# A change to a kernel

A Trainium2 kernel in Tile for eight cores. Each change is traced through the code before it is run; then its result is given, and at the end why.

## The inputs

From the reference program:

~~~python
kernel_name = 'mk_flamingo_gated_d1_seqx_r4_b91f9f'
~~~

The reference program's inputs, by name, type and shape, before any split over the cores:

~~~text
x: bfloat16 [4, 512, 512]
ctx_2048: bfloat16 [4, 512, 512]
mask_Bx1xS2_ff0: bfloat16 [4, 1, 512]
g_xattn: bfloat16 [1]
g_ffn: bfloat16 [1]
L0_ffn_U: bfloat16 [8, 512, 64]
L0_ffn_V: bfloat16 [8, 64, 512]
L0_ffn_W1: bfloat16 [512, 512]
L0_ffn_b1: bfloat16 [512]
L0_ffn_W2: bfloat16 [512, 8]
L0_ffn_b2: bfloat16 [8]
~~~

## The kernel

This version passes the check below.

~~~python
import numpy as np
from concourse import mybir, bass, bass_isa
from concourse.libnrt import (
    PhysicalAddress,
    get_dma_mask_from_physical,
    logical_to_physical_core_id,
)
from concourse.kernels.custom_comms.operand import DstId, remote_transfer
from concourse.masks import make_identity
BF = mybir.dt.bfloat16
F32 = mybir.dt.float32
U16 = mybir.dt.uint16
ALU = mybir.AluOpType
ACT = mybir.ActivationFunctionType
AX = mybir.AxisListType
ET = mybir.EngineType
RED = bass_isa.ReduceOp
GROUPS = [list(range(8))]
P = 128
def input_shard_spec():
    return {
        "x": (("core_a", "core_b"), "hbm", None),
        "ctx_2048": (("core_a", "core_b"), "hbm", None),
        "mask_Bx1xS2_ff0": (("core_a", "core_b"), None, None),
    }
def route(arm, to):
    dst = logical_to_physical_core_id(arm.logical - arm.logical % 8 + to, arm.node_id_4 & 1, trn_type="TRN2")
    pa = PhysicalAddress.from_phys(dst)
    return DstId(rid=pa.rid, pnc=pa.pnc), get_dma_mask_from_physical(arm.pa.phys, dst)
def into_rank0(arm, ranks):
    me = logical_to_physical_core_id(arm.logical - arm.logical % 8, arm.node_id_4 & 1, trn_type="TRN2")
    n = 0
    for r in ranks:
        src = logical_to_physical_core_id(arm.logical - arm.logical % 8 + r, arm.node_id_4 & 1, trn_type="TRN2")
        n += bin(get_dma_mask_from_physical(src, me)).count("1")
    return n
def kernel(tc, ins, outs):
    nc = tc.nc
    x, ctx, mask = ins["x"], ins["ctx_2048"], ins["mask_Bx1xS2_ff0"]
    U, V, W1, W2 = ins["L0_ffn_U"], ins["L0_ffn_V"], ins["L0_ffn_W1"], ins["L0_ffn_W2"]
    b1, b2, g1, g2 = ins["L0_ffn_b1"], ins["L0_ffn_b2"], ins["g_xattn"], ins["g_ffn"]
    out = outs[0]
    with (
        tc.sbuf_pool(name="const", bufs=1) as cp,
        tc.sbuf_pool(name="work", bufs=1) as wp,
        tc.psum_pool(name="pA", bufs=2) as pA,
        tc.psum_pool(name="pB", bufs=2) as pB,
        tc.psum_pool(name="pC", bufs=3) as pC,
        tc.psum_pool(name="pD", bufs=1) as pD,
    ):
        allc = cp.tile([P, 8, 1], F32, name="allc")
        allx = cp.tile([P, 8, 1], F32, name="allx")
        qpeer = cp.tile([P, 2, 512], BF, name="qpeer")
        big = [cp.tile([P, 8, 256], BF, name="big%d" % t) for t in range(4)]
        with (
            tc.collective(
                replica_groups=GROUPS,
                shared_outs=[allc[:], allx[:], qpeer[:]] + [b[:] for b in big],
                sems=12,
            ) as cc,
            tc.manual_schedule(engines={ET.PE, ET.DVE, ET.Activation, ET.Pool, ET.SP}),
        ):
            xs = cp.tile([P, 2, 512], BF, name="xs")
            cs = cp.tile([P, 2, 512], BF, name="cs")
            w1 = cp.tile([P, 4, 512], BF, name="w1")
            w2 = cp.tile([P, 4, 8], BF, name="w2")
            vs = cp.tile([P, 4, 512], BF, name="vs")
            us = cp.tile([P, 4, 8, 64], BF, name="us")
            b1b = cp.tile([P, 512], BF, name="b1b")
            b2b = cp.tile([P, 8], BF, name="b2b")
            gs = cp.tile([P, 2], BF, name="gs")
            mk = cp.tile([P, 512], BF, name="mk")
            nc.sync.dma_start(out=cs[:], in_=ctx[0, :, :].rearrange("(c p) n -> p c n", p=P))
            nc.scalar.dma_start(out=xs[:], in_=x[0, :, :].rearrange("(t p) d -> p t d", p=P))
            nc.sync.dma_start(out=gs[:, 0:1], in_=g1[:].partition_broadcast(P))
            nc.sync.dma_start(out=gs[:, 1:2], in_=g2[:].partition_broadcast(P))
            nc.sync.dma_start(out=mk[:], in_=mask[0, 0, :].partition_broadcast(P))
            nc.sync.dma_start(out=vs[:], in_=V[:, :, :].rearrange("k r d -> (k r) d").rearrange("(c p) d -> p c d", p=P))
            def load_u(c):
                nc.sync.dma_start(out=us[:, c], in_=U[:, c * P:(c + 1) * P, :].rearrange("k p r -> p k r"))
            load_u(0)
            half = nc.tensor.partition_id() % 2
            warm = cp.tile([P, 8], F32, name="warm")
            nc.vector.memset(warm[:], 0.0)
            nc.scalar.activation(warm[:, 0:1], warm[:, 1:2], ACT.Tanh)
            identf = cp.tile([P, P], F32, name="identf")
            make_identity(nc, identf[:])
            ident = cp.tile([P, P], BF, name="ident")
            nc.gpsimd.tensor_copy(ident[:], identf[:])
            mh = cp.tile([P, 4], F32, name="mh")
            nc.vector.memset(mh[:, 0:2], -0.5)
            nc.vector.memset(mh[:, 2:4], 0.5)
            zz = cp.tile([P, 512], BF, name="zz")
            nc.vector.memset(zz[:], 0.0)
            tg = cp.tile([P, 2], F32, name="tg")
            def dummy(n, dep=None):
                d = pB.tile([P, 512], F32, name="B")
                r = zz[:] if dep is None else dep
                for _ in range(n):
                    nc.tensor.matmul(d[:], lhsT=zz[:, 0:P], rhs=r, start=True, stop=True)
            across = pD.tile([P, 2, P], F32, name="dm")
            spare = wp.tile([P, P], F32, name="spare")
            def over_partitions(i, dst, src):
                nc.tensor.transpose(across[:, i, :], src.broadcast_to([P, P]), identf[:])
                return (
                    lambda: nc.vector.tensor_scalar(spare[:], across[:, i, :], 1.0 / 448, 1e-12 / 448, ALU.mult, ALU.max, accum_out=dst),
                    lambda: nc.vector.reciprocal(dst, dst),
                )
            amc = wp.tile([P, 1], F32, name="amc")
            rmc = wp.tile([P, 1], F32, name="rmc")
            st = wp.tile([P, 6], F32, name="st")
            mv = wp.tile([P, 2], F32, name="mv")
            sx1 = wp.tile([P, 1], F32, name="sx1")
            sq1 = wp.tile([P, 1], F32, name="sq1")
            junk = [wp.tile([P, 512], BF, name="junk%d" % t) for t in range(2)]
            ve0 = wp.tile([P, 2], F32, name="ve0")
            rstd = wp.tile([P, 2], F32, name="rstd")
            nm0 = wp.tile([P, 2], F32, name="nm0")
            nb = wp.tile([P, 2], F32, name="nb")
            xn = [wp.tile([P, 512], F32, name="xn%d" % t) for t in range(2)]
            xT = [pA.tile([P, 4, P], F32, name="A") for t in range(2)]
            ax16 = [wp.tile([P, 512], BF, name="ax16%d" % t) for t in range(2)]
            ac16 = wp.tile([P, 2, 512], BF, name="ac16")
            amt = [wp.tile([P, 1], F32, name="amt%d" % t) for t in range(2)]
            rmx = wp.tile([P, 1], F32, name="rmx")
            sc = [wp.tile([P, 1], F32, name="sc%d" % t) for t in range(2)]
            mt = wp.tile([P, 512], F32, name="mt")
            xb = wp.tile([P, 2, 512], F32, name="xb")
            def scale(allt, s, sem, inc):
                cc.wait_inc(sem, inc, acquire=[allt[:]])
                nc.vector.tensor_reduce(s, allt[:].rearrange("p r f -> p (r f)"), AX.X, ALU.min)
            vT = cp.tile([P, 4, 512], BF, name="vT")
            uf = cp.tile([P, 4, 512], BF, name="uf")
            turned = {}
            def v_turn(c):
                if c % 2 == 0:
                    turned["v", c // 2] = pC.tile([P, 8, P], BF, name="C")
                pt = turned["v", c // 2]
                for j in range(4):
                    nc.tensor.transpose(pt[:, c % 2 * 4 + j, :], vs[:, j, c * P:(c + 1) * P], ident[:])
            def v_copy(i):
                nc.scalar.copy(vT[:, 2 * i:2 * i + 2, :], turned["v", i][:].rearrange("p (c j) q -> p c (j q)", c=2))
            def u_turn(j, pool, name):
                if j % 2 == 0:
                    turned["u", j // 2] = pool.tile([P, 4, 2, P], BF, name=name)
                pt = turned["u", j // 2]
                for c in range(4):
                    nc.tensor.transpose(pt[:, c, j % 2, :], us[:, j, :, :].rearrange("p k r -> p (k r)")[:, c * P:(c + 1) * P], ident[:])
            def u_copy(i):
                nc.scalar.copy(uf[:, :, i * 256:i * 256 + 256], turned["u", i][:].rearrange("p c j q -> p c (j q)"))
            ends = wp.tile([P, 2, 2], F32, name="ends")
            scrap = [wp.tile([P, 512], BF, name="scrap%d" % i) for i in range(4)]
            def extreme(t, i):
                lim, op = ((-3.0e38, ALU.max), (3.0e38, ALU.min))[i]
                nc.vector.tensor_scalar(scrap[2 * t + i][:], xs[:, t, :], 1.0, lim, ALU.mult, op, accum_out=ends[:, i, t:t + 1])
            nc.vector.tensor_reduce(amc[:], cs[:], AX.XY, ALU.max, apply_absolute_value=True)
            largest, inverse = over_partitions(0, rmc[:], amc[:])
            dummy(5)
            for c in range(2):
                nc.scalar.activation(ac16[:, c, :], cs[:, c, :], ACT.Abs, scale=16.0)
            nc.scalar.activation(junk[0][:], xs[:, 1, :], ACT.Identity, accum_out=sx1[:])
            nc.gpsimd.tensor_scalar(nm0[:, 1:2], sx1[:], -1.0 / 512, None, ALU.mult)
            nc.scalar.activation(tg[:], gs[:], ACT.Tanh)
            nc.scalar.activation(junk[1][:], xs[:, 1, :], ACT.Square, bias=nm0[:, 1:2], accum_out=sq1[:])
            nc.scalar.activation(mt[:], mk[:], ACT.Identity, scale=tg[:, 0:1])
            nc.vector.bn_stats(st[:], xs[:, 0, :])
            extreme(0, 0)
            nc.vector.bn_aggr(mv[:], st[:])
            nc.gpsimd.tensor_scalar(nm0[:, 0:1], mv[:, 0:1], -1.0, None, ALU.mult)
            nc.gpsimd.tensor_scalar(ve0[:, 0:1], mv[:, 1:2], 1e-5, None, ALU.add)
            largest()
            nc.vector.memset(us[:, 1, 0, 0:1], 0.0)
            nc.vector.tensor_copy(spare[:, 0:1], ac16[:, 1, 0:1])
            inverse()
            inc_c = cc.remote_dma_broadcast_einops(allc[:], rmc[:], remote_sem=cc.sems[0], repeat="R p f -> S p R f")
            for c in range(1, 4):
                load_u(c)
            nc.sync.dma_start(out=w2[:], in_=W2[:, :].rearrange("(c p) k -> p c k", p=P))
            nc.sync.dma_start(out=b1b[:], in_=b1[:].partition_broadcast(P))
            nc.sync.dma_start(out=b2b[:], in_=b2[:].partition_broadcast(P))
            nc.gpsimd.tensor_scalar(ve0[:, 1:2], sq1[:], 1.0 / 512, 1e-5, ALU.mult, ALU.add)
            nc.gpsimd.tensor_tensor(rstd[:], ve0[:], mh[:, 0:2], ALU.pow)
            nc.gpsimd.tensor_tensor(nb[:], nm0[:], rstd[:], ALU.mult)
            extreme(0, 1)
            extreme(1, 0)
            extreme(1, 1)
            v_turn(0)
            v_turn(1)
            nc.gpsimd.tensor_tensor(ends[:], ends[:], rstd[:].unsqueeze(1).broadcast_to([P, 2, 2]), ALU.mult)
            nc.gpsimd.tensor_tensor(ends[:], ends[:], nb[:].unsqueeze(1).broadcast_to([P, 2, 2]), ALU.add)
            CUT, MID, SUB = 576, 320, 768
            qown = wp.tile([P, 2, 512], BF, name="qown")
            qof = qown[:].rearrange("p a b -> p (a b)")
            qt = wp.tile([P, 1024], BF, name="qtc")
            qr = wp.tile([P, 1024], BF, name="qrc")
            cz = wp.tile([P, 1024 - CUT], F32, name="cz")
            qtb = qt[:].bitcast(U16)
            csf = cs[:].rearrange("p a b -> p (a b)")
            scale(allc, sc[1][:], cc.sems[0], inc_c)
            nc.scalar.activation(cz[:], csf[:, CUT:], ACT.Identity, scale=sc[1][:])
            for t in range(2):
                nc.scalar.activation(xn[t][:], xs[:, t, :], ACT.Identity, bias=nb[:, t:t + 1], scale=rstd[:, t:t + 1])
            def ctx_b(lo, hi):
                nc.vector.tensor_scalar(qtb[:, lo:hi], qtb[:, lo:hi], 0x7F80, 0x0040, ALU.bitwise_and, ALU.bitwise_or)
            def ctx_s(lo, hi):
                nc.vector.scalar_tensor_tensor(qr[:, lo:hi], csf[:, lo:hi], sc[1][:], qt[:, lo:hi], ALU.mult, ALU.add)
            def ctx_d(lo, hi):
                nc.vector.tensor_tensor(qof[:, lo:hi], qt[:, lo:hi], qr[:, lo:hi], ALU.subtract)
            nc.vector.tensor_scalar(qt[:], ac16[:].rearrange("p a b -> p (a b)"), sc[1][:], 0.25, ALU.mult, ALU.max)
            ctx_b(CUT, 1024)
            nc.vector.tensor_reduce(amt[0][:], ends[:], AX.XY, ALU.max, apply_absolute_value=True)
            largest, inverse = over_partitions(1, rmx[:], amt[0][:])
            nc.gpsimd.tensor_tensor(qr[:, CUT:], cz[:], qt[:, CUT:], ALU.add)
            ctx_b(0, CUT)
            ctx_s(0, MID)
            largest()
            ctx_d(0, MID)
            inverse()
            inc_x = cc.remote_dma_broadcast_einops(allx[:], rmx[:], remote_sem=cc.sems[1], repeat="R p f -> S p R f")
            nc.gpsimd.tensor_tensor(qof[:, SUB:], qt[:, SUB:], qr[:, SUB:], ALU.subtract)
            ctx_s(MID, CUT)
            ctx_d(CUT, SUB)
            ctx_d(MID, CUT)
            for t in range(2):
                for c in range(4):
                    nc.tensor.transpose(xT[t][:, c, :], xn[t][:, c * P:(c + 1) * P], identf[:])
                nc.scalar.activation(ax16[t][:], xT[t][:].rearrange("p a b -> p (a b)"), ACT.Abs, scale=16.0)
            for c in (2, 3):
                v_turn(c)
            for c in (2, 3):
                u_turn(c, pB, "B")
            for c in (0, 1):
                u_turn(c, pC, "C")
            v_copy(0)
            u_copy(1)
            v_copy(1)
            u_copy(0)
            for arm in tc.SwitchCoreId([ET.Pool], n=256):
                rank = arm.logical % 8
                to, m = route(arm, rank ^ 1)
                cc.remote_dma_fused([
                    remote_transfer(dst_ids=[to], dma_engine_mask=m, remote_sem=cc.sems[2].sem, src=qown[:], dst=qpeer[:])
                ])
            inc_q = 16
            ns = wp.tile([P, 1], F32, name="ns")
            scale(allx, sc[0][:], cc.sems[1], inc_x)
            q_t = [wp.tile([P, 512], BF, name="qtx%d" % t) for t in range(2)]
            q_r = [wp.tile([P, 512], BF, name="qrx%d" % t) for t in range(2)]
            def qa(t):
                nc.vector.tensor_scalar(q_t[t][:], ax16[t][:], sc[0][:], 0.25, ALU.mult, ALU.max)
            def qb(t):
                b = q_t[t][:].bitcast(U16)
                nc.vector.tensor_scalar(b, b, 0x7F80, 0x0040, ALU.bitwise_and, ALU.bitwise_or)
            def qs(t):
                src = xT[t][:].rearrange("p a b -> p (a b)")
                nc.vector.scalar_tensor_tensor(q_r[t][:], src, ns[:], q_t[t][:], ALU.mult, ALU.subtract)
            dq = wp.tile([P, 1], F32, name="dq")
            nc.gpsimd.tensor_scalar(ns[:], sc[0][:], -1.0, None, ALU.mult)
            nc.gpsimd.tensor_tensor(dq[:], sc[0][:], sc[1][:], ALU.mult)
            qa(0)
            qb(0)
            nc.vector.memset(w1[:, :, 0:1], 0.0)
            for c in range(4):
                nc.sync.dma_start(out=w1[:, c, :], in_=W1[c * P:(c + 1) * P, :])
            nc.vector.reciprocal(dq[:], dq[:])
            nc.gpsimd.tensor_tensor(dq[:], dq[:], tg[:, 0:1], ALU.mult)
            for t in range(2):
                nc.gpsimd.tensor_tensor(xb[:, t, :], mt[:], xs[:, t, :], ALU.add)
            qs(0)
            qa(1)
            qb(1)
            qs(1)
            T2 = range(2)
            def both(shape, dt, name):
                return [wp.tile(shape, dt, name=name, bufs=2) for _ in T2]
            pa = [pB.tile([P, 512], F32, name="B") for _ in T2]
            x1 = both([P, 512], F32, "x1")
            sx = both([P, 1], F32, "sx")
            nm = both([P, 1], F32, "nm")
            xc = both([P, 512], BF, "xc")
            mv2 = both([P, 1], F32, "mv2")
            ve = both([P, 1], F32, "ve")
            sd = both([P, 1], F32, "sd")
            rs = both([P, 1], F32, "rs")
            dg = both([P, P], BF, "dg")
            xcT = both([P, 4, P], BF, "xcT")
            hT = both([P, 4, P], BF, "hT")
            mx = both([P, 1], F32, "mx")
            ex = both([P, 8], F32, "ex")
            z = both([P, 8, 64], BF, "z")
            nl = both([P, 8], F32, "nl")
            sm = both([P, 1], F32, "sm")
            fs = both([P, 1], F32, "fs")
            tr = both([P, 1], F32, "tr")
            zT = both([P, 4, P], BF, "zT")
            ot = wp.tile([P, 2, 512], BF, name="ot")
            nrs = both([P, 1], F32, "nrs")
            def attend(t, ks):
                for k in ks:
                    if t == 0 and k == 2:
                        cc.wait_inc(cc.sems[2], inc_q, acquire=[qpeer[:]])
                    q, c = (q_t, q_r)[k // 4][t], k % 4
                    own = c < 2
                    off = (half if own else 1 - half) * 256 + c % 2 * P
                    rhs = qown[:, c, :] if own else qpeer[:, c - 2, :]
                    nc.tensor.matmul(pa[t][:], lhsT=q[:, bass.ds(off, P)], rhs=rhs, start=k == 0, stop=k == 7)
            def residual(t):
                nc.vector.scalar_tensor_tensor(x1[t][:], pa[t][:], dq[:], xb[:, t, :], ALU.mult, ALU.add, accum_out=sx[t][:])
                nc.gpsimd.tensor_scalar(nm[t][:], sx[t][:], -1.0 / 512, 0.0, ALU.mult, ALU.add)
            def centre(t, h):
                cols = slice(h * 256, h * 256 + 256)
                nc.vector.scalar_tensor_tensor(xc[t][:, cols], sx[t][:].broadcast_to([P, 256]), -1.0 / 512, x1[t][:, cols], ALU.mult, ALU.add)
            def spread_of(t):
                nc.scalar.activation(junk[t][:], x1[t][:], ACT.Square, bias=nm[t][:], accum_out=mv2[t][:])
                nc.gpsimd.tensor_scalar(ve[t][:], mv2[t][:], 1.0 / 512, 1e-5, ALU.mult, ALU.add)
                nc.gpsimd.tensor_tensor(sd[t][:], ve[t][:], mh[:, 2:3], ALU.pow)
                if t == 1:
                    nc.gpsimd.tensor_scalar(dg[t][:], ident[:], sd[t][:], 0.0, ALU.mult, ALU.add)
                else:
                    inverse_spread(0)
            def inverse_spread(t):
                nc.gpsimd.tensor_tensor(rs[t][:], ve[t][:], mh[:, 0:1], ALU.pow)
                nc.gpsimd.tensor_scalar(nrs[t][:], rs[t][:], -1.0, None, ALU.mult)
                nc.gpsimd.tensor_tensor(tr[t][:], rs[t][:], tg[:, 1:2], ALU.mult)
            def diagonal(t):
                nc.scalar.activation(dg[t][:], ident[:], ACT.Identity, scale=sd[t][:])
            ph = [[None, None], [None, None]]
            px = [[None, None], [None, None]]
            pv = [None, None]
            pl = [None, None]
            pe = [None, None]
            def transposed(t, h):
                px[t][h] = (pA if h else pC).tile([P, 4, P], BF, name="A" if h else "C")
                for c in (0, 1):
                    nc.tensor.transpose(px[t][h][:, c, :], xc[t][:, (2 * h + c) * P:(2 * h + c + 1) * P], ident[:])
            def evacuate(t, h, copy):
                copy(xcT[t][:, 2 * h:2 * h + 2, :], px[t][h][:, 0:2, :])
            def hidden(t, cs_):
                if ph[t][0] is None:
                    ph[t] = [pC.tile([P, 4, P], F32, name="C") for _ in range(2)]
                for c in cs_:
                    for e in range(4):
                        nc.tensor.matmul(ph[t][e // 2][:, e % 2, :], lhsT=w1[:, c, e * P:(e + 1) * P], rhs=xcT[t][:, c, :], start=e % 2 == 0 and c == 0, stop=False)
            def relu(t):
                for e in range(4):
                    nc.tensor.matmul(ph[t][e // 2][:, e % 2, :], lhsT=b1b[:, e * P:(e + 1) * P], rhs=dg[t][:], start=False, stop=e % 2 == 1)
                nc.scalar.activation(hT[t][:, 0:2, :], ph[t][0][:, 0:2, :], ACT.Relu)
                nc.vector.tensor_scalar(hT[t][:, 2:4, :], ph[t][1][:, 0:2, :], 0.0, None, ALU.max)
            def down(t, cs_):
                if pv[t] is None:
                    pv[t] = pA.tile([P, 8, 64], F32, name="A")
                for c in cs_:
                    nc.tensor.matmul(pv[t][:].rearrange("p k r -> p (k r)"), lhsT=xcT[t][:, c, :], rhs=vT[:, c, :], start=c == 0, stop=c == 3)
            def down_halves(t):
                pv[t] = [(pA if h == 0 else pC).tile([P, 8, 64], F32, name="A" if h == 0 else "C") for h in range(2)]
                for h in range(2):
                    for c in range(4):
                        nc.tensor.matmul(pv[t][h][:, 0:4, :].rearrange("p k r -> p (k r)"), lhsT=xcT[t][:, c, :], rhs=vT[:, c, h * 256:h * 256 + 256], start=c == 0, stop=c == 3)
            def gates(t):
                pl[t] = pD.tile([P, 512], F32, name="dm")
                for e in range(4):
                    nc.tensor.matmul(pl[t][:, 0:8], lhsT=hT[t][:, e, :], rhs=w2[:, e, :], start=e == 0, stop=False)
                nc.tensor.matmul(pl[t][:, 0:8], lhsT=dg[t][:], rhs=b2b[:], start=False, stop=True)
                nc.vector.tensor_scalar(nl[t][:], pl[t][:, 0:8], nrs[t][:], 3.0e38, ALU.mult, ALU.min, accum_out=mx[t][:])
                nc.scalar.activation(ex[t][:], nl[t][:], ACT.Exp, bias=mx[t][:], scale=-1.0, accum_out=sm[t][:])
            def weigh(t):
                for h in range(2):
                    ks = slice(4 * h, 4 * h + 4)
                    v = pv[t][:, ks, :] if t == 0 else pv[t][h][:, 0:4, :]
                    nc.vector.tensor_tensor(z[t][:, ks, :], v, ex[t][:, ks].unsqueeze(2).broadcast_to([P, 4, 64]), ALU.mult)
            def final_scale(t):
                nc.vector.reciprocal(fs[t][:], sm[t][:])
                (nc.gpsimd if t == 0 else nc.vector).tensor_tensor(fs[t][:], fs[t][:], tr[t][:], ALU.mult)
            def turn(t, h, copy):
                zp = (pA if h else pC).tile([P, 4, P], BF, name="A" if h else "C")
                for c in (0, 1):
                    k = 4 * h + 2 * c
                    nc.tensor.transpose(zp[:, c, :], z[t][:, k:k + 2, :].rearrange("p k r -> p (k r)"), ident[:])
                copy(zT[t][:, 2 * h:2 * h + 2, :], zp[:, 0:2, :])
            ov = out[:, :, :].rearrange("b (h t p) d -> t p (b h) d", h=2, t=2)
            po = [[None, None], [None, None]]
            def up(t, h, cs_):
                if po[t][h] is None:
                    po[t][h] = pB.tile([P, 512], F32, name="B")
                for c in cs_:
                    nc.tensor.matmul(po[t][h][:, 0:256], lhsT=zT[t][:, c, :], rhs=uf[:, c, h * 256:h * 256 + 256], start=c == 0, stop=c == 3)
            def result(t, h):
                cols = slice(h * 256, h * 256 + 256)
                nc.vector.scalar_tensor_tensor(ot[:, t, cols], po[t][h][:, 0:256], fs[t][:], x1[t][:, cols], ALU.mult, ALU.add)
            def ship(t):
                halves = [(2 * t + h, slice(h * 256, h * 256 + 256)) for h in range(2)]
                for arm in tc.SwitchCoreId([ET.Pool, ET.SP] + [ET.Activation] * t, n=256):
                    rank = arm.logical % 8
                    to, m = route(arm, 0)
                    if rank != 0:
                        sent = cc.sems[11]
                        for n, cols in halves:
                            cc.remote_dma_fused([
                                remote_transfer(dst_ids=[to], dma_engine_mask=m, remote_sem=cc.sems[3 + 2 * n + rank // 4].sem,
                                                src=ot[:, t, cols], dst=big[n][:, rank, :])
                            ], local_sem=sent)
                        if t == 1:
                            cc.wait_inc(sent, 4 * bin(m).count("1"), acquire_for_writing=[ot[:]], block_collective=True)
                    else:
                        def own(cols=slice(0, 512)):
                            nc.sync.dma_start(out=ov[t, :, 0, cols], in_=ot[:, t, cols])
                        def others(q, n, g):
                            lo, hi = ((1, 4), (4, 8))[g]
                            cols = slice(n % 2 * 256, n % 2 * 256 + 256)
                            cc.wait_inc(cc.sems[3 + 2 * n + g], into_rank0(arm, range(lo, hi)), acquire=[big[n][:, lo:hi, :]])
                            q.dma_start(out=ov[n // 2, :, lo:hi, cols], in_=big[n][:, lo:hi, :])
                        if t == 0:
                            own(slice(0, 256))
                            own(slice(256, 512))
                            for n in (0, 1):
                                for g in range(2):
                                    others(nc.sync, n, g)
                        else:
                            own()
                            for n in (2, 3):
                                others(nc.sync, n, 0)
                                others(nc.scalar, n, 1)
            attend(0, range(8))
            residual(0)
            attend(1, range(6))
            spread_of(0)
            centre(0, 0)
            transposed(0, 0)
            attend(1, (6,))
            centre(0, 1)
            transposed(0, 1)
            attend(1, (7,))
            evacuate(0, 0, nc.vector.tensor_copy)
            evacuate(0, 1, nc.vector.tensor_copy)
            residual(1)
            diagonal(0)
            hidden(0, range(4))
            centre(1, 0)
            relu(0)
            centre(1, 1)
            spread_of(1)
            down(0, (0, 1))
            transposed(1, 0)
            evacuate(1, 0, nc.vector.tensor_copy)
            gates(0)
            inverse_spread(1)
            down(0, (2, 3))
            transposed(1, 1)
            evacuate(1, 1, nc.vector.tensor_copy)
            hidden(1, (0, 1, 2))
            weigh(0)
            final_scale(0)
            turn(0, 0, nc.vector.tensor_copy)
            hidden(1, (3,))
            turn(0, 1, nc.vector.tensor_copy)
            relu(1)
            up(0, 0, range(4))
            result(0, 0)
            up(0, 1, range(4))
            gates(1)
            result(0, 1)
            down_halves(1)
            weigh(1)
            turn(1, 0, nc.vector.tensor_copy)
            turn(1, 1, nc.vector.tensor_copy)
            ship(0)
            final_scale(1)
            up(1, 0, (0, 1))
            up(1, 1, (0,))
            up(1, 0, (2, 3))
            result(1, 0)
            up(1, 1, (1, 2, 3))
            result(1, 1)
            ship(1)
~~~

## The check

Each version is built for the chip and then run in the instruction-level simulator with its race detector on. The run must end, and the outputs must be finite and agree with the reference within bounds. A version can fail by a data race, a semaphore race, a deadlock, NaN or inf, wrong values, a read of memory that it has not written, or a refusal by the build. The simulator fills memory that was never written with NaN and refuses most reads of bytes that still belong to an earlier tile. Tile gives a tile its slot at its first write; tiles of one tag take their slots in the order in which the code first writes them, while other ready work may be reordered; a deadlock over slots is found when the kernel is built. The race detector takes semaphore waits and drains, with what follows from them, as order. Queue order serves between TensorE's matmuls and transposes, except in the row-tile case below; on another engine it does not order a compute instruction's write after an earlier compute instruction's read, whatever the distance. It also counts as data races, when nothing orders them, two engines on one PSUM bank and 32-partition quadrant, reads included; two matmuls from different row tiles of one tiling mode into one bank and quadrant; and two Pool instructions in which different Q7 cores both read or both write the same 16 partitions, the cores being counted from each operand's start partition. A wait on an engine's compute instruction covers its earlier compute instructions. Most reads of SBUF or PSUM bytes last written under another tensor's name are refused, padding included.

## Change 1, to the kernel above

~~~diff
--- before.py
+++ after.py
@@ -51,12 +51,13 @@
         allc = cp.tile([P, 8, 1], F32, name="allc")
         allx = cp.tile([P, 8, 1], F32, name="allx")
         qpeer = cp.tile([P, 2, 512], BF, name="qpeer")
-        big = [cp.tile([P, 8, 256], BF, name="big%d" % t) for t in range(4)]
+        PIECES = [(0, 0, 256), (0, 256, 256), (1, 0, 128), (1, 128, 256), (1, 384, 128)]
+        big = [cp.tile([P, 8, w], BF, name="big%d" % i) for i, (_, _, w) in enumerate(PIECES)]
         with (
             tc.collective(
                 replica_groups=GROUPS,
                 shared_outs=[allc[:], allx[:], qpeer[:]] + [b[:] for b in big],
-                sems=12,
+                sems=14,
             ) as cc,
             tc.manual_schedule(engines={ET.PE, ET.DVE, ET.Activation, ET.Pool, ET.SP}),
         ):
@@ -378,48 +379,47 @@
                     nc.tensor.transpose(zp[:, c, :], z[t][:, k:k + 2, :].rearrange("p k r -> p (k r)"), ident[:])
                 copy(zT[t][:, 2 * h:2 * h + 2, :], zp[:, 0:2, :])
             ov = out[:, :, :].rearrange("b (h t p) d -> t p (b h) d", h=2, t=2)
-            po = [[None, None], [None, None]]
-            def up(t, h, cs_):
-                if po[t][h] is None:
-                    po[t][h] = pB.tile([P, 512], F32, name="B")
+            po = [None] * len(PIECES)
+            def up(n, cs_):
+                t, lo, w = PIECES[n]
+                if po[n] is None:
+                    po[n] = (pD if n == 4 else pB).tile([P, 512], F32, name="dm" if n == 4 else "B")
                 for c in cs_:
-                    nc.tensor.matmul(po[t][h][:, 0:256], lhsT=zT[t][:, c, :], rhs=uf[:, c, h * 256:h * 256 + 256], start=c == 0, stop=c == 3)
-            def result(t, h):
-                cols = slice(h * 256, h * 256 + 256)
-                nc.vector.scalar_tensor_tensor(ot[:, t, cols], po[t][h][:, 0:256], fs[t][:], x1[t][:, cols], ALU.mult, ALU.add)
+                    nc.tensor.matmul(po[n][:, 0:w], lhsT=zT[t][:, c, :], rhs=uf[:, c, lo:lo + w], start=c == 0, stop=c == 3)
+            def result(n):
+                t, lo, w = PIECES[n]
+                nc.vector.scalar_tensor_tensor(ot[:, t, lo:lo + w], po[n][:, 0:w], fs[t][:], x1[t][:, lo:lo + w], ALU.mult, ALU.add)
             def ship(t):
-                halves = [(2 * t + h, slice(h * 256, h * 256 + 256)) for h in range(2)]
+                mine = [n for n, piece in enumerate(PIECES) if piece[0] == t]
                 for arm in tc.SwitchCoreId([ET.Pool, ET.SP] + [ET.Activation] * t, n=256):
                     rank = arm.logical % 8
                     to, m = route(arm, 0)
                     if rank != 0:
-                        sent = cc.sems[11]
-                        for n, cols in halves:
+                        sent = cc.sems[13]
+                        for n in mine:
+                            _, lo, w = PIECES[n]
                             cc.remote_dma_fused([
                                 remote_transfer(dst_ids=[to], dma_engine_mask=m, remote_sem=cc.sems[3 + 2 * n + rank // 4].sem,
-                                                src=ot[:, t, cols], dst=big[n][:, rank, :])
+                                                src=ot[:, t, lo:lo + w], dst=big[n][:, rank, :])
                             ], local_sem=sent)
                         if t == 1:
-                            cc.wait_inc(sent, 4 * bin(m).count("1"), acquire_for_writing=[ot[:]], block_collective=True)
+                            cc.wait_inc(sent, 2 * len(PIECES) * bin(m).count("1"), acquire_for_writing=[ot[:]], block_collective=True)
                     else:
                         def own(cols=slice(0, 512)):
                             nc.sync.dma_start(out=ov[t, :, 0, cols], in_=ot[:, t, cols])
                         def others(q, n, g):
                             lo, hi = ((1, 4), (4, 8))[g]
-                            cols = slice(n % 2 * 256, n % 2 * 256 + 256)
+                            cols = slice(PIECES[n][1], PIECES[n][1] + PIECES[n][2])
                             cc.wait_inc(cc.sems[3 + 2 * n + g], into_rank0(arm, range(lo, hi)), acquire=[big[n][:, lo:hi, :]])
-                            q.dma_start(out=ov[n // 2, :, lo:hi, cols], in_=big[n][:, lo:hi, :])
+                            q.dma_start(out=ov[t, :, lo:hi, cols], in_=big[n][:, lo:hi, :])
                         if t == 0:
                             own(slice(0, 256))
                             own(slice(256, 512))
-                            for n in (0, 1):
-                                for g in range(2):
-                                    others(nc.sync, n, g)
                         else:
                             own()
-                            for n in (2, 3):
-                                others(nc.sync, n, 0)
-                                others(nc.scalar, n, 1)
+                        for n in mine:
+                            others(nc.sync, n, 0)
+                            others(nc.scalar if t else nc.sync, n, 1)
             attend(0, range(8))
             residual(0)
             attend(1, range(6))
@@ -454,21 +454,20 @@
             hidden(1, (3,))
             turn(0, 1, nc.vector.tensor_copy)
             relu(1)
-            up(0, 0, range(4))
-            result(0, 0)
-            up(0, 1, range(4))
+            up(0, range(4))
+            result(0)
+            up(1, range(4))
             gates(1)
-            result(0, 1)
+            result(1)
             down_halves(1)
             weigh(1)
             turn(1, 0, nc.vector.tensor_copy)
             turn(1, 1, nc.vector.tensor_copy)
             ship(0)
             final_scale(1)
-            up(1, 0, (0, 1))
-            up(1, 1, (0,))
-            up(1, 0, (2, 3))
-            result(1, 0)
-            up(1, 1, (1, 2, 3))
-            result(1, 1)
+            for n in (2, 3, 4):
+                up(n, (0, 1))
+            for n in (2, 3, 4):
+                up(n, (2, 3))
+                result(n)
             ship(1)
~~~

### Trace

1. The hunks, in order.
   - Hunk 1: `PIECES` lists five (t, lo, w) entries. `big` goes from four [P,8,256] tiles to five, of widths 256, 256, 128, 256 and 128. `sems` goes from 12 to 14.
   - Hunk 2: `up`/`result` are indexed by piece n. `po[4]` comes from pD tag "dm", the other pieces from pB tag "B".
   - Hunk 2, `ship`: it loops over `mine`. `sent` moves from `cc.sems[11]` to `cc.sems[13]`. The final local wait goes from `4 * popcount` to `2 * len(PIECES) * popcount`. Receive columns come from `PIECES`, and the receive loops are merged.
   - Hunk 3: the calls are renamed. The tail becomes `up(n,(0,1))` for 2, 3, 4, then `up(n,(2,3))` and `result(n)` for each.

2. Space and coverage. The old `big` held 4 × 8 × 256 × 2 = 16384 bytes per partition. The new one holds 8 × 2 × (256+256+128+256+128) = 16 × 1024 = 16384 bytes, so there is no growth in data. Pieces of t=0 cover 0–256 and 256–512. Pieces of t=1 cover 0–128, 128–384 and 384–512. Both tile 512 columns exactly.

3. Semaphore indices. Could a remote index collide with `sent`? `3 + 2 * n + rank // 4` gives 3,4 for n=0, 7,8 for n=2 and 11,12 for n=4. Index 11 was the old `sent`, which moves to 13. Indices 0, 1 and 2 serve allc, allx and qpeer. The highest index is 13 and `sems=14` holds it. No collision.

4. PSUM slots of tag "B", two buffers. `pa` and the earlier tiles come before. `po[0]` and `po[1]` are written by `up(0)` and `up(1)` and read by `result(0)` and `result(1)`, both issued before `up(2)`. `po[2]` and `po[3]` take those slots after the reads. Does anything need a third B slot while both are held? `po[4]` does not: `pD if n == 4`. Pieces 2 and 3 need only the two slots freed by t=0, so no cycle forms.

5. PSUM slot of tag "dm", one buffer. Its tiles are `across`, `pl[0]`, `pl[1]`, then `po[4]`. The last reader of `pl[1]` is the `nl[1]` tensor_scalar in `gates(1)`; the exponential reads `nl`, not `pl`. `gates(1)` stands before `up(4,(0,1))`, so the slot comes free without anything in the tail. `po[4]` is [P,512] F32, one bank of 2 KiB.

6. Accumulation groups. Piece 2 runs c=0,1, then pieces 3 and 4 do, then the groups resume at c=2. Three groups are open together. The Trainium skill's PSUM page says a first matmul clears the written bits of its whole 2 KiB bank in the quadrants written, which would harm a group sharing that bank. Here there are two B slots and one dm slot, three different banks, so each c=0 start clears only its own. Closed by the separate `po[n]` tiles.

7. Bank collisions in the tail. `result(2)` reads the bank of `po[2]` on VectorE while TensorE runs `up(3,(2,3))` into another bank. No two engines need one bank unordered; each result depends on the stop matmul of its own tile.

8. Operands of `up` and `result`. For n=3, rhs is `uf[:, c, 128:384]` and out is `po[3][:, 0:256]`. For n=4, rhs is `uf[:, c, 384:512]` and out is 128 columns. `zT[1]` halves come from `turn(1,0)` (c 0,1) and `turn(1,1)` (c 2,3), both issued earlier. `result(4)` writes `ot[:, 1, 384:512]` and reads `x1[1]` at the same columns. `fs[1]` is written by `final_scale(1)` before. All legal and written.

9. Receive side on rank 0. For t=1, n=2 waits on sems 7 and 8, n=3 on 9 and 10, n=4 on 11 and 12. Each is fed by one transfer per sending rank: ranks 1–3 for g=0 and 4–7 for g=1. `into_rank0` counts one per mask bit per rank, unchanged, and each semaphore receives one piece. Activation is in the switch list when t=1, so `nc.scalar` is available; for t=0 the expression picks `nc.sync`. The source `big[n][:, lo:hi, :]` has width w and so does `cols`. The destination `ov[t, ...]` matches `n // 2` for old pieces. Sound.

10. Local completion on ranks 1–7. The lines are `local_sem=sent` in the loop over `mine`, and `cc.wait_inc(sent, 2 * len(PIECES) * bin(m).count("1"), ...)` at t=1. Let p be the popcount of m. In the passing code `ship(0)` sends n=0,1 and `ship(1)` sends n=2,3: four transfers, awaited as 4p. That is p per transfer, one per engine in the mask, the same unit by which `into_rank0` counts remote arrivals. In the new code `ship(0)` sends 2 pieces and `ship(1)` sends 3, five transfers, giving 5p. The wait asks for 2 × 5 × p = 10p.

11. Could the unit be 2p per transfer, which would make 10p right? Then the passing code would have raised the semaphore to 8p while waiting for 4p. Such a wait could be met by different subsets of the increments, which the check counts as a semaphore race, and it would not cover all reads of `ot` that `acquire_for_writing=[ot[:]]` claims. Since that code passes, one per mask bit per transfer is the reading that fits. The body of `remote_dma_fused` is not printed, so the inference rests on this constant.

12. Could other increments supply the missing 5p? `cc.sems[13]` is named only as `sent`. The allc, allx and qpeer transfers use 0, 1 and 2 with no `local_sem`. No other transfer raises it. With p = 16, for instance, the semaphore stops at 80 while the wait wants 160. The wait carries `block_collective=True`, so the sending ranks never pass it.

13. Weighing. Tiles, banks, columns and remote semaphores all hold. The one fault is the local wait, which asks for twice what five sends deliver, on every schedule and on seven of the eight cores. No data fault is met before it; rank 0 can finish its receives while the senders stay blocked. The forecast is a hang at the wait on `sent` in `ship(1)`.

Verdict before the run: it deadlocks (chance of passing: 12 in 100).

### Result

The version deadlocked.

~~~text
concourse.bass_interp.DeadlockException: Deadlock detected!
 Core 5 deadlocked waiting for Sem97 (barrier_Pool_Activation_PE_DVE_SP_release), sem=0 is_ge 1 in instruction I-10116
 Core 5 deadlocked waiting for Sem108 (collective_7_88), sem=0 is_ge 48 in instruction I-12612
~~~

## Trying a fix

Step 10's doubled wait on `sent`, ten shares against five. Core 5's Sem108 is likely `cc.sems[7]`, padded at the join to rank 0's 48 (3 × 16). Its zero fits padding held behind the blocked Pool wait, whose own line is not printed. The local count must match five sends.

~~~diff
--- before.py
+++ after.py
@@ -404,5 +404,5 @@
                             ], local_sem=sent)
                         if t == 1:
-                            cc.wait_inc(sent, 2 * len(PIECES) * bin(m).count("1"), acquire_for_writing=[ot[:]], block_collective=True)
+                            cc.wait_inc(sent, len(PIECES) * bin(m).count("1"), acquire_for_writing=[ot[:]], block_collective=True)
                     else:
                         def own(cols=slice(0, 512)):
~~~

Two sends in `ship(0)` and three in `ship(1)` each add the mask's popcount, so the wait now asks exactly what arrives, as four sends did before. The Pool wait can end and later padding can follow. Tiles and remote slots stay as traced. The remaining risk is a fault in the new PSUM order or in the narrow pieces that the hang hid; the code shows none, so a pass is likely. Chance of passing: 92 in 100.

The patched version passed the check.

The run confirms that five shares per sending core, `len(PIECES) * bin(m).count("1")`, let every core finish with right outputs; the patched version was not run on a chip. It does not confirm that Sem108 is `cc.sems[7]`, nor the padding behind it: both rest on a likely reading. The patch cures the fault. It adds no order, gives up none of the five pieces, and the code shows no other place to mend.

## Why change 1 failed

The rule is that a wait's total may not exceed what the sends and any other increments on its semaphore deliver; a wait that is to cover all of the sends where nothing else raises the semaphore, as here, must ask for exactly their sum. The unit comes from the code's own counts, since the body of `remote_dma_fused` is not printed. Before the change the literal 4 matched the four sends of `ship(0)` and `ship(1)`. A chip would be harmed too (not run): the Trainium skill's page on debugging hangs lists unsatisfiable semaphore waits as a cause of hangs.

The trace in hindsight. Steps 10 to 12 decided it, and they hold. Recounted, the bytes (16384), the remote piece indices 3 to 12 with 13 for `sent`, and the slot orders hold as well. Step 11 inferred the unit per send from the version that passes; the patched version's pass bears it out. Step 12's 80 and 160 were an example with an assumed p of 16. Step 13 forecast the hang at the wait on `sent`; the message prints no line that names that wait, so the way from it to the two printed waits is likely only. The patched version passed with one count changed, so the check found no second fault behind the hang.

To carry over. When a change alters how many sends share one local semaphore, recount the sends over all calls and compare with the awaited total, taking the per-send unit from the version that passes.
